# A change to a kernel

A Trainium2 kernel in raw Bass. Each change is traced through the code before it is run; then its result is given, and at the end why.

## The inputs

From the reference program:

~~~python
kernel_name = 'mk_prb_d1_jaxref_r4_eb16c9'
_drawn_inputs = setup_inputs
def setup_inputs(seed: int=0):
    np.random.seed(seed)
    _w = jnp.asarray
    def _L0_attn_setup():
        import jax, jax.numpy as jnp
        import numpy as np
        D_MODEL = 256
        STATE_DIM = 64
        BATCH = 4
        SEQ_LEN = 1024
        key = jax.random.key(seed)
        k_u, k_B, k_C = jax.random.split(key, 3)
        u = jax.random.normal(k_u, (BATCH, SEQ_LEN, D_MODEL), dtype=jnp.float32)
        log_lambda = jnp.linspace(2.94, 4.6, STATE_DIM, dtype=jnp.float32)
        B_w = jax.random.normal(k_B, (STATE_DIM, D_MODEL), dtype=jnp.float32) / np.sqrt(D_MODEL)
        C_w = jax.random.normal(k_C, (D_MODEL, STATE_DIM), dtype=jnp.float32) / np.sqrt(STATE_DIM)
        D = jnp.ones((D_MODEL,), dtype=jnp.float32)
        return {'u': u, 'log_lambda': log_lambda, 'B_w': B_w, 'C_w': C_w, 'D': D}
    _L0_attn_in = _L0_attn_setup()
    def _L0_ffn_setup():
        import jax, jax.numpy as jnp
        import numpy as np
        B, S, D, E, F = (4, 512, 256, 8, 1024)
        MIN_CAPACITY = 4
        def _make_waff():
            g = D // E
            scale = E / D
            w = np.zeros((E, D), np.float32)
            for i in range(E):
                w[i, i * g:(i + 1) * g] = scale
            return jnp.asarray(w)
        key = jax.random.key(seed)
        ks = jax.random.split(key, 6)
        inputs = jax.random.normal(ks[0], (B, S, D), dtype=jnp.float32)
        W1 = jax.random.normal(ks[1], (E, D, F), dtype=jnp.float32) * (1.0 / np.sqrt(D))
        b1 = jnp.zeros((E, F), dtype=jnp.float32)
        W2 = jax.random.normal(ks[2], (E, F, D), dtype=jnp.float32) * (1.0 / np.sqrt(F))
        b2 = jnp.zeros((E, D), dtype=jnp.float32)
        return {'inputs': inputs, 'waff': _make_waff(), 'W1': W1, 'b1': b1, 'W2': W2, 'b2': b2, 'affinity_threshold': jnp.float32(0.5)}
    _L0_ffn_in = _L0_ffn_setup()
    _d = {'L0_attn_u': _L0_attn_in['u'], 'L0_attn_log_lambda': _L0_attn_in['log_lambda'], 'L0_attn_B_w': _L0_attn_in['B_w'], 'L0_attn_C_w': _L0_attn_in['C_w'], 'L0_attn_D': _L0_attn_in['D'], 'L0_ffn_waff': _L0_ffn_in['waff'], 'L0_ffn_W1': _L0_ffn_in['W1'], 'L0_ffn_b1': _L0_ffn_in['b1'], 'L0_ffn_W2': _L0_ffn_in['W2'], 'L0_ffn_b2': _L0_ffn_in['b2'], 'L0_ffn_affinity_threshold': _L0_ffn_in['affinity_threshold']}
    _x0 = _d['L0_attn_u']
    _d['L0_attn_u'] = jax.random.normal(jax.random.fold_in(jax.random.key(seed), 1), (16, 512, 256), dtype=_x0.dtype)
    del _x0
    return _d
def setup_inputs(seed=0):
    import zlib
    import numpy as np
    out = dict(_drawn_inputs(seed))
    spreads = {'L0_attn_D': (1.0, 0.2), 'L0_ffn_b1': (0.0, 0.302), 'L0_ffn_b2': (0.0, 0.1)}
    factors = {}
    for name, (base, spread) in spreads.items():
        noise = np.random.default_rng([zlib.crc32(name.encode()), seed]).standard_normal(out[name].shape)
        drawn = base * np.exp(spread * noise) if base else spread * noise
        out[name] = jnp.asarray(drawn.astype(out[name].dtype))
    for name, factor in factors.items():
        out[name] = (out[name] * factor).astype(out[name].dtype)
    return out
~~~

## The kernel

This version passes the check below. Parts that the changes do not touch are left out, as marked.

~~~python
import concourse.bass as bass
from concourse import mybir
from contextlib import ExitStack
F32 = mybir.dt.float32
F16 = mybir.dt.float16
I32 = mybir.dt.int32
ACT = mybir.ActivationFunctionType
ALU = mybir.AluOpType
AX = mybir.AxisListType
P = 128
def moe_ssm_kernel(nc, u, log_lambda, B_w, C_w, D_w, waff, W1, b1, W2, b2, threshold, out, xn_dram, base_dram, num_dram):
    B, S, D = u.shape
    N = B_w.shape[0]
    E, _, F = W1.shape
    Q = S // P
    T = B * Q
    TE = T * E
    TOKENS = B * S
    K = D // P
    C = F // P
    W = 2 * P
    NT = TOKENS // W + E - 1
    NS = 2 * NT
    PAIRS = B // 2
    UW = K * F
    NE = N + E
    QD = Q * D
    assert N == 64 and B * E == P and K * F == C * D and PAIRS == E and NT % 2 == 1
    EPS = 1e-5
    XS = 2.0 ** 11
    NEAR = -(2.0 ** -25)
    UNITS = 2 * E
    LATE = 4
    EARLY = UNITS - LATE
    PEEL = 10
    u_v = u.rearrange("b (p q) d -> p b (q d)", q=Q)
    xn_v = xn_dram.rearrange("(b p q) d -> p b (q d)", p=P, q=Q)
    base_v = base_dram.rearrange("(b p q) d -> p b (q d)", p=P, q=Q)
    out_rows = out.rearrange("b s d -> (b s) d")
    w1_v = W1.rearrange("e (k p) f -> e p k f", p=P)
    w2_v = W2.rearrange("e (c p) d -> e p c d", p=P)
    bmax_rows = num_dram.rearrange("(r m) c -> r (m c)", m=2)[8:9, :]
    with ExitStack() as ctx:
        def sb(name, cols, dt=F32, rows=P):
            return ctx.enter_context(nc.sbuf_tensor(name, [rows, cols], dt))
        def sem(name):
            return ctx.enter_context(nc.semaphore(name))
        def part(t, off, n):
            return t[:, off:off + n]
        area = sb("area", 4 * E * UW // 2)
        ring = sb("ring", 4 * UW)
        work = sb("work", 10 * QD)
        ident = sb("ident", P)
        ones = sb("ones", P)
# ... lines 55 to 61 left out
        c_bc = sb("c_bc", D)
        b1t = sb("b1t", E * C)
        gelu_b = sb("gelu_b", E * C)
        lam = sb("lam", 4)
        lam_c = lam[:, 3:4]
        small = sb("small", 96)
        bmax = sb("bmax", 2 * E)
        rstd = sb("rstd", T)
        exps = sb("exps", UNITS, I32)
        exp_h = sb("exp_h", E, I32)
        tmp_i = sb("tmp_i", 2 * E, I32)
        wnorm = sb("wnorm", E)
        thr_bc = sb("thr_bc", 1)
        wsum = sb("wsum", UNITS + 2)
        wmax = sb("wmax", UNITS)
        scale_w = sb("scale_w", UNITS)
        inv_in = sb("inv_in", E)
        h_scale = sb("h_scale", E)
        inv_out = sb("inv_out", E)
        tri16 = sb("tri16", P, F16)
        ones16 = sb("ones16", P, F16)
        rc16 = sb("rc16", E, F16)
        w9 = sb("w9", E + 1)
        end9 = sb("end9", E + 1)
        tile_expert = sb("tile_expert", NT, I32)
        idx_x = sb("idx_x", 8, I32)
        idx_b = sb("idx_b", 8, I32)
        bits = sb("bits", 8, I32)
        search, cnt = small[:, 64:72], small[:, 72:80]
        area16 = area[:, :].bitcast(F16)
        HALF16 = 2 * E * UW
        def high(e, w, off, n):
            return area16[:, w * HALF16 + e * 2 * UW + off:w * HALF16 + e * 2 * UW + off + n]
        def low(e, w, off, n):
            return area16[:, w * HALF16 + e * 2 * UW + UW + off:w * HALF16 + e * 2 * UW + UW + off + n]
        def xn_(b):
            return part(area, b // 2 * 4 * QD + b % 2 * QD, QD)
        def xu_(b):
            return part(area, b // 2 * 4 * QD + 2 * QD + b % 2 * QD, QD)
        def xn_cols(i):
            return part(area, i * 4 * QD, 2 * QD)
        def xu_cols(i):
            return part(area, i * 4 * QD + 2 * QD, 2 * QD)
        TG = T // 4
        PLANE = TG * NS // 2
# ... lines 107 to 124 left out
        def twice(x):
            return x.bitcast(F16).rearrange("p (t two) -> p t two", two=2)
# ... lines 127 to 143 left out
        def late_at(n):
            return part(area, (UNITS - 1) * UW, UW) if n % 2 == 0 else raw_late
        def raw_at(n):
            return {14: g_bc, 15: part(area, (UNITS - 1) * UW, UW)}.get(n, raw[n % 4])
# ... lines 148 to 155 left out
        HW = C * W
        h32 = part(ring, 0, HW)
        hpar = [part(ring, HW, HW), part(ring, 2 * HW, HW)]
        hhi = [x[:, 0:HW // 2].bitcast(F16) for x in hpar]
# ... lines 160 to 166 left out
        def psum(name, cols):
            return ctx.enter_context(nc.psum_tensor(name, [P, cols], F32))
# ... lines 169 to 172 left out
        ps_num = psum("ps_num", TE)
        ps_g = psum("ps_g", TE)
        ps_bu = [ps_bu0, ps_bu1]
        AFF_AT = TE - 1
        ps_h = [ps_t[:, 0:512], ps_t[:, 512:1024], ps_y[:, 0:512], ps_y[:, 512:1024]]
        CQ = C // 4
        QW = CQ * W
        ps_x = [ps_num, ps_g]
        ps_o = ps_bu
        s = {n: sem(n) for n in (
            "p_early", "p_late", "consts", "pe_const", "dve_const", "act_const", "lam_exp",
            "x_in0", "x_in1", "x_in2", "x_in3", "x_in4", "x_in5", "x_in6", "x_in7", "x_in8",
            "w_in0", "w_in1", "w_in2", "w_in3", "w_late0", "w_late1",
            "ve_ok", "std", "rstd_ok", "xn_ok", "xt_ok", "xt_out", "bu_ok", "scan_ok", "num_ok", "y_ok", "dx_ok", "base_ok",
            "xn_out0", "xn_out1", "xn_out2", "xn_out3", "xn_out4", "xn_out5", "xn_out6", "xn_out7",
            "base_out0", "base_out1", "base_out2", "base_out3", "base_out4", "base_out5", "base_out6", "base_out7",
            "wsum_ok", "bound_ok", "wscale_ok", "whi_ok", "wlo_ok", "g_pe", "g_out", "c_ok", "b1_ok",
            "low_ok", "dve_chain", "r_pool", "bmax_ok", "bmax_out", "bmax_in", "bmax_used", "scales_ok",
            "xnorm_ok", "xroot_ok", "gelu_ok", "aff_ok", "affsum_ok", "rows_t", "aff_t", "rows_ok", "oh_ok", "counts_ok", "exp_ok", "counts_used", "tiles_ok", "sig_ok", "cap_ok",
            "search", "key_hi_ok", "hi_found", "key_lo_ok", "lo_found", "places_ok", "plane_used", "idx_ok",
            "kept_ok", "kept_t", "kept_read", "slots_ok", "kept_inv", "mask_ok",
            "gx0", "gx1", "gb0", "gb1", "sc0", "sc1", "ix", "ib", "gates", "cleared",
            "f_xt", "f_xhi", "f_xlo", "f_h", "f_gelu", "f_hhi", "f_hlo", "f_y", "f_yr", "f_ym", "f_o")}
        def zero_out(i):
            return [ps_t[:, S:S + 2 * D], ps_g[:, 0:2 * D], ps_bu0[:, 0:2 * D], ps_bu1[:, 0:2 * D]][i]
        block = ctx.enter_context(nc.Block())
        w_in = [s[f"w_in{n}"] for n in range(4)]
        base_out = [s[f"base_out{n}"] for n in range(8)]
        xn_out = [s[f"xn_out{n}"] for n in range(8)]
        def wait(eng, sm, v):
            if not (isinstance(v, int) and v <= 0):
                eng.wait_ge(sm, v)
        def every_q(x, q):
            return x.rearrange("n (p q) -> n q p", q=Q)[:, q, :]
        def unit(n):
            return n % E, n // E
        SUMS = (1, 2, 3, 4, 6, 7, 8, 9, 10, 11, 12, 14)
        HIGHS = (3, 4, 5, 6, 7, 8, 9, 11, 12, 13, 14, 15)
        def xn_free(eng, i):
            eng.wait_ge(xn_out[i], 16)
            eng.wait_ge(s["dx_ok"], 2 * (2 * i + 2))
            eng.wait_ge(s["xt_ok"], K * (2 * i + 2))
        def home_free(eng, n):
            if n >= EARLY:
                eng.wait_ge(s["kept_inv"], 1)
            if n % 2 == 1:
                eng.wait_ge(base_out[n // 2], 16)
            elif n < EARLY:
                xn_free(eng, n // 2)
        @block.sync
        def _(sp):
            def u_in(i):
                sp.dma_start(xu_cols(i).rearrange("p (b c) -> p b c", b=2), u_v[:, 2 * i:2 * i + 2, :]).then_inc(s[f"x_in{i + 1}"], 16)
# ... lines 226 to 239 left out
            def xn_store(i):
                sp.wait_ge(s["xn_ok"], 2 * i + 2)
                sp.dma_start(xn_v[:, 2 * i:2 * i + 2, :], xn_cols(i).rearrange("p (b c) -> p b c", b=2)).then_inc(xn_out[i], 16)
            def base_store(i):
                sp.wait_ge(s["base_ok"], 2 * i + 2)
                sp.dma_start(base_v[:, 2 * i:2 * i + 2, :], xu_cols(i).rearrange("p (b c) -> p b c", b=2)).then_inc(base_out[i], 16)
# ... lines 246 to 301 left out
        def _(pool):
            g = nc.gpsimd
            link_n = [0]
            def link(ins):
                link_n[0] += 1
                ins.then_inc(s["r_pool"], 1)
                pool.wait_ge(s["r_pool"], link_n[0])
# ... lines 309 to 325 left out
            def gate(before):
                wait(pool, s["gates"], before)
                g.tensor_tensor(cnt[:, 5:6], ones[:, 0:1], ones[:, 0:1], ALU.add).then_inc(s["gates"], 1)
            pool.wait_ge(s["p_late"], 4 * 16)
            for b in range(B):
# ... lines 331 to 339 left out
                last.then_inc(s["dx_ok"], 1)
            pool.wait_ge(s["sig_ok"], 1)
            cap, whole, over = small[:, 21:22], small[:, 17:18], small[:, 18:19]
            link(g.tensor_scalar(cap, small[:, 18:19], float(S), None, ALU.mult))
# ... lines 344 to 346 left out
            link(g.tensor_tensor(cap, whole, over, ALU.subtract))
            g.tensor_scalar(cap, cap, 4.0, float(S), ALU.max, ALU.min).then_inc(s["cap_ok"], 1)
            for i in range(8):
                pool.wait_ge(xn_out[i], 16)
# ... lines 351 to 363 left out
            def is_tile(j):
                return not isinstance(j, int) or 0 <= j < NT
# ... lines 366 to 380 left out
            def out_and_base(t_out, t_base, ro, rb, gate_no):
# ... lines 382 to 385 left out
                if is_tile(t_base):
                    g.tensor_copy(idx_b[:, 2 * rb:2 * rb + 2], idx_all[:, bass.ds(t_base * 2, 2)]).then_inc(s["ib"], 1)
                if is_tile(t_out):
                    for h in range(2):
# ... lines 390 to 404 left out
            def step(m, r, gate_no):
                if is_tile(m):
                    gate_no = rows_in(m, r, gate_no)
                return out_and_base(m - 7, m - 5, (r + 1) % 4, (r + 3) % 4, gate_no)
# ... lines 409 to 424 left out
            for p in range(2):
                pool.wait_ge(sc[p], 32 * ((NT + 1 - p) // 2))
        @block.scalar
        def _(act):
# ... lines 429 to 437 left out
            def deviation(i):
                cols = slice(2 * i * Q, (2 * i + 2) * Q)
                act.wait_ge(s["ve_ok"], i + 1)
                a.activation(rstd[:, cols], ve[:, cols], ACT.Sqrt).then_inc(s["std"], 1)
            def normal(b):
                act.wait_ge(s["rstd_ok"], b // 2 + 1)
                for q in range(Q):
                    t = b * Q + q
                    last = a.activation(xn_(b)[:, q * D:(q + 1) * D], xu_(b)[:, q * D:(q + 1) * D], ACT.Identity,
                                        scale=rstd[:, t:t + 1], bias=nmr[:, t:t + 1])
                last.then_inc(s["xn_ok"], 1)
            def turned(b):
                for k in range(K):
                    act.wait_ge(s["xt_ok"], K * b + k + 1)
                    wait(act, s["bu_ok"], b - 1)
                    a.copy(xnt[b % 2][:, k, :], ps_t[:, k * S:(k + 1) * S]).then_inc(s["xt_out"], 1)
            def weight_sum(n, junk):
                act.wait_ge(w_in[n % 4], 16 * (n // 4 + 1))
                wait(act, s["wsum_ok"], n)
                a.activation(junk, raw_at(n), ACT.Abs, accum_out=wsum[:, n:n + 1]).then_inc(s["wsum_ok"], 1)
            def high_part(n, src):
                e, w = unit(n)
                act.wait_ge(s["wscale_ok"], min(n, EARLY) + 1)
                if n == UNITS - 1:
                    act.wait_ge(s["wlo_ok"], n)
                home_free(act, n)
                a.activation(high(e, w, 0, UW), src, ACT.Copy, scale=scale_w[:, n:n + 1]).then_inc(s["whi_ok"], 1)
            def zero_rows(i):
                act.wait_ge(s["g_pe"], (7, 7, 7, 8)[i])
                act.wait_ge(s["wsum_ok"], EARLY + 2)
                a.copy(g_bc[:, 2 * i * D:(2 * i + 2) * D], zero_out(i)).then_inc(s["g_out"], 1)
# ... lines 469 to 472 left out
            act.wait_ge(s["p_early"], 4 * 16)
            a.activation(lam[0:N, 1:2], lam[0:N, 0:1], ACT.Exp, scale=-1.0).then_inc(s["lam_exp"], 1)
            for b in range(B):
                if b % 2 == 0 and b // 2 + 1 < PAIRS:
# ... lines 477 to 481 left out
                if b == 1:
                    act.wait_ge(s["b1_ok"], 1)
                    a.activation(small[:, 0:E], ps_g[:, 0:E], ACT.Sqrt).then_inc(s["act_const"], 1)
                    a.activation(gelu_b[:, :], b1t[:, :], ACT.Gelu).then_inc(s["gelu_ok"], 1)
                if b == 13:
                    act.wait_ge(s["xnorm_ok"], 1)
                    a.activation(sq0, xnorm, ACT.Sqrt).then_inc(s["xroot_ok"], 1)
                if b in HIGHS:
                    high_part(HIGHS.index(b), raw_at(HIGHS.index(b)))
                if b in SUMS:
                    weight_sum(SUMS.index(b), junk)
            a.activation(small[:, 62:63], lam_c, ACT.Exp)
            act.wait_ge(s["aff_ok"], 1)
            a.activation(signs, aff, ACT.Copy, accum_out=small[:, 16:17]).then_inc(s["affsum_ok"], 1)
            act.wait_ge(s["rows_t"], 1)
            a.copy(a_rows, ps_t[:, 0:S]).then_inc(s["rows_ok"], 1)
            act.wait_ge(s["aff_t"], 1)
            a.activation(small[:, 20:21], ps_num[:, AFF_AT:AFF_AT + 1], ACT.Exp, scale=-1.0 / (TOKENS * E), bias=thr_bc[:, :]).then_inc(s["exp_ok"], 1)
            a.activation(small[:, 62:63], lam_c, ACT.Gelu)
            act.wait_ge(s["dx_ok"], 2 * B)
# ... lines 502 to 504 left out
            def then(ins):
                chain[0] += 1
                ins.then_inc(s["search"], 1)
                act.wait_ge(s["search"], chain[0])
            def find(keys, digits, found, between):
                for n in range(digits):
                    then(a.activation(signs, keys, ACT.Sign, bias=bias, accum_out=total))
                    then(a.activation(above, total, ACT.Sign, bias=shift))
                    last = a.activation(bias, above, ACT.Identity, scale=-(2.0 ** (digits - 2 - n)), bias=bias)
                    if n < digits - 1:
                        then(last)
                        if between:
                            between(n)
                last.then_inc(found, 1)
            def second_half(n):
                if n == 4:
                    split_x(0, 0)
                    zero_rows(0)
                    zero_rows(1)
                if n == 5:
                    act.wait_ge(s["scales_ok"], 1)
                    step(0, 0)
                    zero_rows(2)
                    zero_rows(3)
                if n == 7:
                    step(1, 1)
                if n == 10:
                    step(2, 0)
            def split_x(j, p):
                act.wait_ge(s["f_xt"], j + 1)
                if not (isinstance(j, int) and j < 2):
                    act.wait_ge(s["f_h"], (j - 1) * 4)
                a.activation(xhi[p].rearrange("p k t -> p (k t)"), ps_x[p][:, 0:K * W], ACT.Copy,
                             scale=XS).then_inc(s["f_xhi"], 1)
            def hidden(j, between=None):
                e = act.value_load(tile_expert[0:1, bass.ds(j, 1)], min_val=0, max_val=E - 1)
                for qt in range(4):
                    act.wait_ge(s["f_h"], j * 4 + (1 + qt))
                    if not (isinstance(j, int) and j < 1):
                        act.wait_ge(s["f_hlo"], (j - 1) * 4 + (1 + qt))
                    for c in range(qt * CQ, (qt + 1) * CQ):
                        ins = a.activation(h32[:, c * W:(c + 1) * W], ps_h[qt][:, c % CQ * W:(c % CQ + 1) * W], ACT.Gelu,
                                           bias=b1t[:, bass.ds(e * C + c, 1)], scale=inv_in[:, bass.ds(e, 1)])
                    ins.then_inc(s["f_gelu"], 1)
                    if qt == 1 and between:
                        between()
            def step(j, p):
                if isinstance(j, int) and j == 0:
                    hidden(0, lambda: split_x(1, 1))
                elif isinstance(j, int) and j in (4, 5):
                    hidden(j)
                    split_x(j + 1, 1 - p)
                else:
                    split_x(j + 1, 1 - p)
                    hidden(j)
                if isinstance(j, int) and 4 <= j < 4 + LATE:
                    n = EARLY + j - 4
                    act.wait_ge(s[f"w_late{n % 2}"], 16 * ((n - EARLY) // 2 + 1))
                    high_part(n, late_at(n))
            act.wait_ge(s["key_hi_ok"], 1)
            find(key_hi, 14, s["hi_found"], None)
            act.wait_ge(s["key_lo_ok"], 1)
            find(key_hi, 16, s["lo_found"], second_half)
            for j in range(3, PEEL):
                step(j, j % 2)
            with act.Fori(PEEL // 2, NT // 2) as i:
                for p in range(2):
                    step(i * 2 + p, p)
            hidden(NT - 1)
        @block.tensor
        def _(pe):
            t = nc.tensor
            pe.wait_ge(s["consts"], 1)
            def turn(b):
                pe.wait_ge(s["xn_ok"], b + 1)
                for k in range(K):
                    wait(pe, s["xt_out"], K * (b - 1) + k + 1)
                    for q in range(Q):
                        last = t.transpose(every_q(ps_t[:, k * S:(k + 1) * S], q),
                                           xn_(b)[:, q * D + k * P:q * D + (k + 1) * P], ident[:])
                    last.then_inc(s["xt_ok"], 1)
            turn(0)
            pe.wait_ge(s["p_early"], 4 * 16)
            for k in range(K):
                t.transpose(ps_bu1[:, k * N:(k + 1) * N], st_b[:, k * P:(k + 1) * P], ident[0:N, 0:N])
            for k in range(K):
                t.transpose(ps_bu1[0:N, 128 + k * P:128 + (k + 1) * P], st_c[:, k, :], ident[:])
# ... lines 592 to 594 left out
            def states_in(b):
                pe.wait_ge(s["xt_out"], K * (b + 1))
                wait(pe, s["scan_ok"], b - 1)
                for k in range(K):
                    last = t.matmul(ps_bu[b % 2][0:NE, :], bwk[:, k, :], xnt[b % 2][:, k, :], start=(k == 0), stop=(k == K - 1))
                last.then_inc(s["bu_ok"], 1)
            def routed(b):
                pe.wait_ge(s["scan_ok"], b + 1)
                for q in range(Q):
                    last = t.transpose(ps_num[:, q * P + b * E:q * P + (b + 1) * E], every_q(hs[b % 2][N:NE, :], q),
                                       ident[N:NE, N:NE])
                last.then_inc(s["num_ok"], 1)
            def states_out(b):
                pe.wait_ge(s["scan_ok"], b + 1)
                wait(pe, s["base_ok"], b)
                for q in range(Q):
                    last = t.matmul(ps_y[:, q * D:(q + 1) * D], every_q(hs[b % 2][0:N, :], q), ct[0:N, :],
                                    start=True, stop=True)
                last.then_inc(s["y_ok"], 1)
            def constants():
                pe.wait_ge(s["p_late"], 4 * 16)
                t.matmul(ps_g[:, 128:128 + D], ones[0:E, :], st_b2, start=True, stop=True)
                t.transpose(ps_g[:, 384:384 + E * C], st_b1, ident[0:E * C, 0:E * C])
                for k in range(K):
                    last = t.matmul(ps_g[:, 0:E], ones[:], watsq[:, k * E:(k + 1) * E], start=(k == 0), stop=(k == K - 1))
                last.then_inc(s["pe_const"], 1)
            def bound(n, dst):
                return t.matmul(dst, wsum[:, n:n + 1].to_broadcast([P, P]), ident[:], start=True, stop=True)
# ... lines 623 to 639 left out
            def zero_row(e):
                n = E + e
                pe.wait_ge(w_in[n % 4], 16 * (n // 4 + 1))
                pe.wait_ge(s["gelu_ok"], 1)
                if e == 2:
                    pe.wait_ge(s["wscale_ok"], EARLY)
                if e == 4:
                    pe.wait_ge(s["counts_used"], 1)
                for c in range(C):
                    last = t.matmul(zero_out(e // 2)[:, e % 2 * D:(e % 2 + 1) * D],
# ... lines 650 to 654 left out
            routed(B - 1)
            pe.wait_ge(s["aff_ok"], 1)
            pe.wait_ge(s["xt_out"], K * B)
            for q in range(Q):
                last = t.transpose(every_q(ps_t[:, 0:S], q), aff[:, q * P:(q + 1) * P], ident[:])
            last.then_inc(s["rows_t"], 1)
            pe.wait_ge(s["affsum_ok"], 1)
            t.matmul(ps_num[:, AFF_AT:AFF_AT + 1], ones[:], small[:, 16:17], start=True, stop=True).then_inc(s["aff_t"], 1)
            states_out(B - 2)
            zero_row(2)
            def tokens_of(g):
                pe.wait_ge(s["places_ok"], g + 1)
                pe.wait_ge(s["exp_ok"], 1)
                for i in range(TG):
                    last = t.matmul(ps_num[:, g * NS:(g + 1) * NS], lo16[g][:, i, :], planes[g][:, i, :],
                                    start=(i == 0), stop=(i == TG - 1))
                last.then_inc(s["plane_used"], 1)
            pe.wait_ge(s["oh_ok"], 1)
            pe.wait_ge(s["consts"], 2)
            pe.wait_ge(s["scan_ok"], B)
            t.matmul(ps_bu0[:, 0:E], tri16[:], rc16[:], start=True, stop=True)
            t.matmul(ps_bu1[:, 0:E], ones16[:], rc16[:], start=True, stop=True).then_inc(s["counts_ok"], 1)
            states_out(B - 1)
            zero_row(3)
# ... lines 679 to 685 left out
            def kept_rows():
                pe.wait_ge(s["kept_ok"], 1)
                for q in range(Q):
                    last = t.transpose(ps_num[:, q * P:(q + 1) * P], every_q(eq_rows, q), ident[:])
                last.then_inc(s["kept_t"], 1)
            def late_bounds():
                pe.wait_ge(s["wsum_ok"], UNITS)
                for n in range(EARLY, UNITS):
                    last = bound(n, ps_g[:, (n - EARLY) * P:(n - EARLY + 1) * P])
                last.then_inc(s["bound_ok"], 1)
            def kept_slots():
                for i in range(T):
                    if i % TG == 0:
                        pe.wait_ge(s["slots_ok"], i // TG + 1)
                    last = t.matmul(ps_num[:, 0:NS], lo16[i // TG][:, i % TG, :], planes[i // TG][:, i % TG, :], start=(i == 0), stop=(i == T - 1))
                last.then_inc(s["kept_inv"], 1)
            gx = [s["gx0"], s["gx1"]]
            def rows_t(j, p, k):
                pe.wait_ge(gx[p], k * 32 + 32)
                if not (isinstance(j, int) and j < 2):
                    pe.wait_ge(s["f_xlo"], j - 1)
                for kk in range(K):
                    for h in range(2):
                        last = t.transpose(ps_x[p][:, kk * W + h * P:kk * W + (h + 1) * P],
                                           xg[p][:, h * D + kk * P:h * D + (kk + 1) * P], ident[:])
                last.then_inc(s["f_xt"], 1)
            def up_weights(j):
                e = pe.value_load(tile_expert[0:1, bass.ds(j, 1)], min_val=0, max_val=E - 1)
                return pe.snap(e * (2 * UW))
            def up(j, p, w0, between=None):
                pe.wait_ge(s["f_xlo"], j + 1)
                for qt in range(4):
                    if not (isinstance(j, int) and j < 1):
                        pe.wait_ge(s["f_gelu"], (j - 1) * 4 + (1 + qt))
                    for c in range(qt * CQ, (qt + 1) * CQ):
                        dst = ps_h[qt][:, c % CQ * W:(c % CQ + 1) * W]
                        for k in range(K):
# ... lines 723 to 726 left out
                            last = t.matmul(dst, wl, xhi[p][:, k, :], start=False, stop=(k == K - 1))
                    last.then_inc(s["f_h"], 1)
                    if qt == 1 and between:
                        between()
# ... lines 731 to 753 left out
            pe.wait_ge(s["tiles_ok"], 1)
            pe.wait_ge(s["wlo_ok"], E)
            def step(j, p, k):
                first = j if isinstance(j, int) else PEEL
                if first == 3:
                    pe.wait_ge(s["f_xlo"], 4)
                    late_bounds()
                if first not in (0, 4, 5):
                    rows_t(j + 1, 1 - p, k + p)
                if first == 0:
                    pe.wait_ge(s["rows_ok"], 1)
                    pe.wait_ge(s["base_ok"], B)
                    pe.wait_ge(s["g_out"], 1)
                    def second_rows():
                        pe.wait_ge(s["g_out"], 2)
                        rows_t(1, 1, 0)
                    up(0, 0, first_weights, second_rows)
                else:
                    up(j, p, up_weights(j))
                if first == 4:
                    pe.wait_ge(s["wscale_ok"], EARLY + 1)
                    rows_t(5, 1, 2)
                    kept_rows()
                if first == 5:
                    pe.wait_ge(s["mask_ok"], 1)
                    rows_t(6, 0, 3)
                if first > 0:
                    down(j - 1, 1 - p)
                if first == 4:
                    pe.wait_ge(s["kept_read"], 1)
                    kept_slots()
# ... lines 785 to 795 left out
        def _(dve):
            v = nc.vector
            link_n = [0]
            def link(ins):
                link_n[0] += 1
                ins.then_inc(s["dve_chain"], 1)
                dve.wait_ge(s["dve_chain"], link_n[0])
            def power_of_two(dst, src, n, exps):
                link(v.tensor_scalar(exps, src.bitcast(I32), 23, None, ALU.logical_shift_right))
                link(v.tensor_scalar(exps, exps, -1.0, 268.0, ALU.mult, ALU.add))
                link(v.tensor_scalar(exps, exps, 250.0, 4.0, ALU.min, ALU.max))
                link(v.tensor_scalar(dst.bitcast(I32), exps, 23, None, ALU.logical_shift_left))
            def moments(b):
                dve.wait_ge(s[f"x_in{b}" if b < 2 else f"x_in{b // 2 + 1}"], 16)
                for q in range(Q):
                    c = (b * Q + q) * 6
                    last = v.bn_stats(stats[:, c:c + 6], xu_(b)[:, q * D:(q + 1) * D])
                return last
            def variance(i):
                c0, c1 = 2 * i * Q, (2 * i + 2) * Q
                for c in range(c0, c1):
                    last = v.bn_aggr(mv[:, 2 * c:2 * c + 2], stats[:, c * 6:(c + 1) * 6])
                link(last)
                v.tensor_scalar(ve[:, c0:c1], mv[:, 2 * c0:2 * c1].rearrange("p (t m) -> p t m", m=2)[:, :, 1],
                                EPS, None, ALU.add).then_inc(s["ve_ok"], 1)
            def rstd_of(i):
                c0, c1 = 2 * i * Q, (2 * i + 2) * Q
                r_, v_, n_ = rstd[:, c0:c1], ve[:, c0:c1], newt[:, c0:c1]
                dve.wait_ge(s["ve_ok"], i + 1)
                dve.wait_ge(s["std"], i + 1)
                link(v.reciprocal(r_, r_))
                link(v.scalar_tensor_tensor(out=n_, in0=r_, scalar=-0.5, in1=r_, op0=ALU.mult, op1=ALU.mult))
                link(v.tensor_tensor(n_, n_, v_, ALU.mult))
                link(v.scalar_tensor_tensor(out=r_, in0=n_, scalar=1.5, in1=r_, op0=ALU.add, op1=ALU.mult))
                v.scalar_tensor_tensor(out=nmr[:, c0:c1], in0=mv[:, 2 * c0:2 * c1].rearrange("p (t m) -> p t m", m=2)[:, :, 0],
                                       scalar=-1.0, in1=r_, op0=ALU.mult, op1=ALU.mult).then_inc(s["rstd_ok"], 1)
            def states(b):
                dve.wait_ge(s["bu_ok"], b + 1)
                wait(dve, s["y_ok"], b - 1)
                v.tensor_tensor_scan(hs[b % 2][0:NE, :], lam_c[0:NE, :].to_broadcast([NE, S]), ps_bu[b % 2][0:NE, :], 0.0,
                                     ALU.mult, ALU.add).then_inc(s["scan_ok"], 1)
            def add_y(b):
                dve.wait_ge(s["y_ok"], b + 1)
                dve.wait_ge(s["dx_ok"], 2 * b + 2)
                v.tensor_tensor(xu_(b), ps_y[:, :], xu_(b), ALU.add).then_inc(s["base_ok"], 1)
            def scale_from(n, count, sums):
                m, ex = wmax[:, n:n + count], exps[:, n:n + count]
                link(v.tensor_reduce(m, sums.rearrange("p (n c) -> p n c", c=P), AX.X, ALU.max))
                link(v.tensor_scalar(ex, m.bitcast(I32), 23, None, ALU.logical_shift_right))
                link(v.tensor_scalar(ex, ex, -1.0, 268.0, ALU.mult, ALU.add))
                link(v.tensor_scalar(ex, ex, 250.0, 4.0, ALU.min, ALU.max))
                v.tensor_scalar(scale_w[:, n:n + count].bitcast(I32), ex, 23, None,
                                ALU.logical_shift_left).then_inc(s["wscale_ok"], 1)
            def weight_scales(n):
                dve.wait_ge(s["bound_ok"], n + 1)
                scale_from(n, 1, ps_g[:, 0:P])
            def late_scales():
                dve.wait_ge(s["bound_ok"], EARLY + 1)
                scale_from(EARLY, LATE, ps_g[:, 0:LATE * P])
            def low_part(n, src):
                e, w = unit(n)
                dve.wait_ge(s["whi_ok"], n + 1)
                home_free(dve, n)
                v.scalar_tensor_tensor(out=low(e, w, 0, UW), in0=src, scalar=scale_w[:, n:n + 1], in1=high(e, w, 0, UW),
                                       op0=ALU.mult, op1=ALU.subtract).then_inc(s["wlo_ok"], 1)
            late_order = (12, 14, 13, 15)
            def largest(n):
                dve.wait_ge(w_in[n % 4], 16 * (n // 4 + 1))
                dve.wait_ge(s["wsum_ok"], EARLY + list(late_order).index(n))
                v.tensor_reduce(wsum[:, n:n + 1], raw_at(n), AX.X, ALU.max, apply_absolute_value=True).then_inc(s["wsum_ok"], 1)
            def te(x):
                return x.rearrange("p (t e) -> p t e", e=E)
            def et(x):
                return x.rearrange("p (e t) -> p t e", e=E)
            def bt_(x):
                return x.rearrange("p (t a) -> p t a", a=1).to_broadcast([P, T, E])
            def be_(x):
                return x.rearrange("p (a e) -> p a e", a=1).to_broadcast([P, T, E])
# ... lines 874 to 889 left out
            def setup():
                dve.wait_ge(s["pe_const"], 2)
                v.tensor_copy(c_bc[:, :], ps_g[:, 128:128 + D])
                v.tensor_copy(b1t[:, :], ps_g[:, 384:384 + E * C]).then_inc(s["b1_ok"], 1)
                dve.wait_ge(s["b1_ok"], 1)
                v.tensor_reduce(bmax[:, 0:E], b1t[:, :].rearrange("p (e c) -> p e c", c=C), AX.X, ALU.max,
                                apply_absolute_value=True).then_inc(s["bmax_ok"], 1)
            def w_norms():
                dve.wait_ge(s["act_const"], 1)
                link(v.tensor_scalar(small[:, 8:16], small[:, 0:8], 1e-30, None, ALU.max))
                link(v.reciprocal(small[:, 24:32], small[:, 8:16]))
                v.tensor_tensor(small[:, 32:40], small[:, 24:32], ps_g[:, 0:E], ALU.mult).then_inc(s["dve_const"], 1)
                dve.wait_ge(s["dve_const"], 2)
                link(v.tensor_tensor(small[:, 8:16], small[:, 0:8], small[:, 32:40], ALU.add))
                link(v.tensor_scalar(wnorm[:, :], small[:, 8:16], 0.5, None, ALU.mult))
            def square_norms():
                var = mv[:, :].rearrange("p (b q m) -> p b q m", q=Q, m=2)[:, :, :, 1]
                link(v.tensor_tensor(newt[:, :], rstd[:, :], rstd[:, :], ALU.mult))
                v.tensor_tensor(xnorm.rearrange("p (q b) -> p b q", q=Q), newt[:, :].rearrange("p (b q) -> p b q", q=Q), var,
                                ALU.mult).then_inc(s["xnorm_ok"], 1)
            def norms():
                dve.wait_ge(s["xroot_ok"], 1)
                dve.wait_ge(s["xnorm_ok"], 1)
                link(v.tensor_scalar(sq1, sq0, 1e-30, None, ALU.max))
                link(v.reciprocal(ratio, sq1))
                link(v.tensor_tensor(sq1, ratio, xnorm, ALU.mult))
                link(v.tensor_tensor(ratio, sq1, sq0, ALU.add))
                link(v.tensor_scalar(xnorm, ratio, 0.5 * float(D) ** 0.5, None, ALU.mult))
            def denominators():
                link(v.tensor_tensor(te(den), bt_(xnorm), be_(wnorm[:, :]), ALU.mult))
                link(v.tensor_scalar(den, den, 1e-9, None, ALU.add))
                weight_scales(SUMS.index(B - 2))
                link(v.reciprocal(rden, den))
# ... lines 923 to 953 left out
            dve.wait_ge(s["num_ok"], B)
            v.tensor_tensor(aff, ps_num[:, 0:TE], rden, ALU.mult).then_inc(s["aff_ok"], 1)
            dve.wait_ge(s["aff_ok"], 1)
            link(v.tensor_reduce(rowmax, te(aff), AX.X, ALU.max))
            link(v.tensor_tensor(te(gap), te(aff), bt_(rowmax), ALU.subtract))
            dve.wait_ge(s["exp_ok"], 1)
            link(v.tensor_scalar(small[:, 17:18], small[:, 20:21], 1.0, None, ALU.add))
            v.reciprocal(small[:, 18:19], small[:, 17:18]).then_inc(s["sig_ok"], 1)
            link(v.scalar_tensor_tensor(out=te(pick), in0=te(gap), scalar=NEAR, in1=be_(order),
                                        op0=ALU.is_ge, op1=ALU.mult))
            link(v.tensor_reduce(best, te(pick), AX.X, ALU.max))
            dve.wait_ge(s["rows_ok"], 1)
            cap = small[:, 21:22]
            link(v.tensor_scalar(eq_rows, a_rows, 0.0, 0.0, ALU.is_ge, ALU.add, accum_out=cnt[:, 2:3]))
            dve.wait_ge(s["cap_ok"], 1)
            sign, kth, kneg = small[:, 22:23], small[:, 23:24], small[:, 17:18]
            link(v.tensor_tensor(kneg, cnt[:, 2:3], cap, ALU.is_lt))
# ... lines 971 to 980 left out
            so_far = scan_e.rearrange("p (e t) -> p e t", e=E)[:, :, T - 1]
            v.tensor_copy(rc16[:], so_far).then_inc(s["oh_ok"], 1)
            add_y(B - 2)
            dve.wait_ge(s["key_hi_ok"], 1)
            link(v.tensor_scalar(key_i, eq_rows.bitcast(I32), 0xFFFF, None, ALU.bitwise_and))
            v.tensor_copy(low_half, key_i).then_inc(s["low_ok"], 1)
            dve.wait_ge(s["counts_ok"], 1)
            n_e, t_incl, adj, tiles_e = small[:, 0:8], small[:, 24:32], small[:, 32:40], small[:, 48:56]
            link(v.tensor_copy(end9[:, 1:E + 1], ps_bu1[:, 0:E]))
# ... lines 990 to 997 left out
            link(v.tensor_tensor(n_e, ps_bu0[:, 0:E], w9[:, 0:E], ALU.subtract))
            v.scalar_tensor_tensor(out=adj, in0=adj, scalar=float(W), in1=n_e, op0=ALU.mult, op1=ALU.add).then_inc(s["counts_used"], 1)
            dve.wait_ge(s["counts_used"], 1)
            link(v.tensor_tensor(pos4.rearrange("p (e t) -> p e t", e=E), scan_e.rearrange("p (e t) -> p e t", e=E),
                                 adj.rearrange("p (e a) -> p e a", a=1).to_broadcast([P, E, T]), ALU.add))
# ... lines 1003 to 1007 left out
            def both(x):
                return x.rearrange("p (t a) -> p t a", a=1).to_broadcast([P, T, 2])
# ... lines 1010 to 1013 left out
            def pairs(x):
                return x.rearrange("p t (j two) -> p t j two", two=2)
            def of(x, n):
                return x.rearrange("p t (a two) -> p t a two", a=1).to_broadcast([P, TG, n // 2, 2])
            def places(g):
                def row(n):
                    return iota16[:, 0:n].rearrange("p (a j two) -> p a j two", a=1, two=2).to_broadcast([P, TG, n // 2, 2])
# ... lines 1021 to 1023 left out
                if g == 3:
                    dve.wait_ge(s["rows_t"], 1)
                    dve.wait_ge(s["affsum_ok"], 1)
                link(v.tensor_tensor(pairs(planes[g]), row(NS), of(hi16[:, cols, :], NS), ALU.is_equal))
                if g == 0:
# ... lines 1029 to 1052 left out
            link(v.tensor_scalar(te_f, te_f, float(E - 1), None, ALU.min))
            v.tensor_copy(tile_expert[:, :], te_f).then_inc(s["tiles_ok"], 1)
            def kept():
                dve.wait_ge(s["lo_found"], 1)
# ... lines 1057 to 1072 left out
            def kept_places():
                dve.wait_ge(s["kept_t"], 1)
                v.tensor_tensor(te(gap), te(ps_num[:, 0:S]), et(oh), ALU.mult).then_inc(s["kept_read"], 1)
                dve.wait_ge(s["kept_read"], 1)
                link(v.tensor_reduce(kept_tok.rearrange("p (b q) -> p q b", q=Q), gap.rearrange("p (q b e) -> p q b e", q=Q, e=E),
                                     AX.X, ALU.add))
                link(v.tensor_copy(mtok16, both(kept_tok)))
                dve.wait_ge(s["plane_used"], 4)
                for i in range(4):
                    v.tensor_tensor(pairs(planes[i]), pairs(planes[i]), of(mtok16[:, i * TG:(i + 1) * TG, :], NS),
                                    ALU.mult).then_inc(s["slots_ok"], 1)
            def kept_mask():
                dve.wait_ge(s["kept_inv"], 1)
                dve.wait_ge(s["idx_ok"], 1)
                v.tensor_scalar(mask_slot, ps_num[:, 0:NS], 0.5, None, ALU.is_ge).then_inc(s["mask_ok"], 1)
            def tile_scales():
                ex_in = exps[:, 0:E]
                link(v.tensor_scalar(tmp_i[:, 0:E], ex_in, -1.0, 254.0 - 11.0, ALU.mult, ALU.add))
                link(v.tensor_scalar(tmp_i[:, 0:E], tmp_i[:, 0:E], 1.0, None, ALU.max))
                v.tensor_scalar(inv_in[:, :].bitcast(I32), tmp_i[:, 0:E], 23, None, ALU.logical_shift_left).then_inc(s["scales_ok"], 1)
                dve.wait_ge(s["scales_ok"], 1)
                link(v.scalar_tensor_tensor(out=small[:, 48:56], in0=inv_in[:, :], scalar=float(D) * 2.0 ** 15 * XS,
                                            in1=bmax[:, E:2 * E], op0=ALU.mult, op1=ALU.add))
                power_of_two(h_scale[:, :], small[:, 48:56], E, exp_h[:, :])
            def out_scales(e0, e1, scaled):
                dve.wait_ge(s["wscale_ok"], scaled)
                t_ = tmp_i[:, e0:e1]
                link(v.scalar_tensor_tensor(out=t_, in0=exps[:, E + e0:E + e1], scalar=-1.0, in1=exp_h[:, e0:e1],
                                            op0=ALU.mult, op1=ALU.subtract))
                link(v.tensor_scalar(t_, t_, 381.0, None, ALU.add))
                link(v.tensor_scalar(t_, t_, 1.0, 254.0, ALU.max, ALU.min))
                link(v.tensor_scalar(inv_out[:, e0:e1].bitcast(I32), t_, 23, None, ALU.logical_shift_left))
            gb = [s["gb0"], s["gb1"]]
            sc = [s["sc0"], s["sc1"]]
            def x_low(j, p):
                dve.wait_ge(s["f_xhi"], j + 1)
                v.scalar_tensor_tensor(out=xlo[p].rearrange("p k t -> p (k t)"), in0=ps_x[p][:, 0:K * W], scalar=XS,
                                       in1=xhi[p].rearrange("p k t -> p (k t)"), op0=ALU.mult,
                                       op1=ALU.subtract).then_inc(s["f_xlo"], 1)
            def h_parts(j, p):
                e = dve.value_load(tile_expert[0:1, bass.ds(j, 1)], min_val=0, max_val=E - 1)
                for qt in range(4):
                    cs = slice(qt * QW, (qt + 1) * QW)
                    dve.wait_ge(s["f_gelu"], j * 4 + (1 + qt))
                    if qt == 0 and not (isinstance(j, int) and j < 2):
                        dve.wait_ge(s["f_y"], j - 1)
                    v.tensor_scalar(hhi[p][:, cs], h32[:, cs], h_scale[:, bass.ds(e, 1)], None,
                                    ALU.mult).then_inc(s["f_hhi"], 1)
                    dve.wait_ge(s["f_hhi"], j * 4 + (1 + qt))
                    v.scalar_tensor_tensor(out=hlo[p][:, cs], in0=h32[:, cs], scalar=h_scale[:, bass.ds(e, 1)],
                                           in1=hhi[p][:, cs], op0=ALU.mult, op1=ALU.subtract).then_inc(s["f_hlo"], 1)
            halves = [slice(h * D, (h + 1) * D) for h in range(2)]
            def drained(j, p):
                e = dve.value_load(tile_expert[0:1, bass.ds(j, 1)], min_val=0, max_val=E - 1)
                dve.wait_ge(s["f_y"], j + 1)
                if not (isinstance(j, int) and j < 2):
                    dve.wait_ge(s["f_o"], j - 1)
                for hs_ in halves:
                    last = v.scalar_tensor_tensor(out=yr[p][:, hs_], in0=ps_o[p][:, hs_], scalar=inv_out[:, bass.ds(e, 1)],
                                                  in1=g_bc[:, bass.ds(e * D, D)], op0=ALU.mult, op1=ALU.subtract)
                last.then_inc(s["f_yr"], 1)
            def result(j, p, k):
                dve.wait_ge(s["f_yr"], j + 1)
                dve.wait_ge(gb[p], k * 32 + 32)
                for h, hs_ in enumerate(halves):
                    last = v.scalar_tensor_tensor(out=yr[p][:, hs_], in0=yr[p][:, hs_],
                                                  scalar=mask_slot[:, bass.ds(j * 2 + h, 1)], in1=bg[p][:, hs_],
                                                  op0=ALU.mult, op1=ALU.add)
                last.then_inc(s["f_ym"], 1)
                dve.wait_ge(s["f_ym"], j + 1)
                if not (isinstance(k, int) and k == 0):
                    dve.wait_ge(sc[p], k * 32)
                v.tensor_tensor(og[p].rearrange("p (h d) -> p h d", h=2), yr[p].rearrange("p (h d) -> p h d", h=2),
                                c_bc[:, :].rearrange("p (a d) -> p a d", a=1).to_broadcast([P, 2, D]),
                                ALU.add).then_inc(s["f_o"], 1)
            def step(j, p, k):
                x_low(j + 1, 1 - p)
                h_parts(j, p)
                if isinstance(j, int) and j < 4 + LATE:
                    low_part(EARLY + j - 4, late_at(EARLY + j - 4))
                result(j - 3, 1 - p, k - 2 + p)
                drained(j - 1, 1 - p)
            def zero_sum():
                dve.wait_ge(s["g_out"], PAIRS // 2)
                t_ = part(work, 2 * TE, 4 * D)
                link(v.tensor_tensor(t_, g_bc[:, 0:4 * D], g_bc[:, 4 * D:8 * D], ALU.add))
                link(v.tensor_tensor(t_[:, 0:2 * D], t_[:, 0:2 * D], t_[:, 2 * D:4 * D], ALU.add))
                link(v.tensor_tensor(t_[:, 0:D], t_[:, 0:D], t_[:, D:2 * D], ALU.add))
                v.tensor_tensor(c_bc[:, :], c_bc[:, :], t_[:, 0:D], ALU.add).then_inc(s["c_ok"], 1)
                dve.wait_ge(s["c_ok"], 1)
# ... lines 1163 to 1185 left out
            h_parts(3, 1)
            dve.wait_ge(s["f_yr"], 2)
            out_scales(E // 2, E, EARLY + 1)
            kept_places()
# ... lines 1190 to 1210 left out
_INS = ["L0_attn_u", "L0_attn_log_lambda", "L0_attn_B_w", "L0_attn_C_w", "L0_attn_D", "L0_ffn_waff",
        "L0_ffn_W1", "L0_ffn_b1", "L0_ffn_W2", "L0_ffn_b2", "L0_ffn_affinity_threshold"]
def kernel(**inputs):
# ... lines 1214 to 1218 left out
    for name in _INS:
# ... lines 1220 to 1223 left out
        args.append(nc.dram_tensor(name, a.shape, F32, kind="ExternalInput").ap())
    shape = inputs["L0_attn_u"].shape
    out = nc.dram_tensor("out", shape, F32, kind="ExternalOutput").ap()
    rows = [shape[0] * shape[1], shape[2]]
    xn = nc.dram_tensor("xn_rows", rows, F32).ap()
    base = nc.dram_tensor("base_rows", rows, F32).ap()
    num = nc.dram_tensor("router_rows", [shape[0] * inputs["L0_ffn_waff"].shape[0], shape[1]], F32).ap()
# ... lines 1231 to 1234 left out
~~~

## The check

Each version is built for the chip and then run in the instruction-level simulator with its race detector on. The run must end, and the outputs must be finite and agree with the reference within bounds. A version can fail by a data race, a semaphore race, a deadlock, NaN or inf, wrong values, a read of memory that it has not written, or a refusal by the build. The simulator fills memory that was never written with NaN and refuses most reads of bytes that still belong to an earlier tile.

## Change 1, to the kernel above

~~~diff
--- before.py
+++ after.py
@@ -33,6 +33,7 @@
     LATE = 4
     EARLY = UNITS - LATE
     PEEL = 10
+    BOTH = 3
     u_v = u.rearrange("b (p q) d -> p b (q d)", q=Q)
     xn_v = xn_dram.rearrange("(b p q) d -> p b (q d)", p=P, q=Q)
     base_v = base_dram.rearrange("(b p q) d -> p b (q d)", p=P, q=Q)
@@ -77,6 +78,7 @@
         scale_w = sb("scale_w", UNITS)
         inv_in = sb("inv_in", E)
         h_scale = sb("h_scale", E)
+        h_act = sb("h_act", 4 * E)
         inv_out = sb("inv_out", E)
         tri16 = sb("tri16", P, F16)
         ones16 = sb("ones16", P, F16)
@@ -188,7 +190,7 @@
             "base_out0", "base_out1", "base_out2", "base_out3", "base_out4", "base_out5", "base_out6", "base_out7",
             "wsum_ok", "bound_ok", "wscale_ok", "whi_ok", "wlo_ok", "g_pe", "g_out", "c_ok", "b1_ok",
             "low_ok", "dve_chain", "r_pool", "bmax_ok", "bmax_out", "bmax_in", "bmax_used", "scales_ok",
-            "xnorm_ok", "xroot_ok", "gelu_ok", "aff_ok", "affsum_ok", "rows_t", "aff_t", "rows_ok", "oh_ok", "counts_ok", "exp_ok", "counts_used", "tiles_ok", "sig_ok", "cap_ok",
+            "xnorm_ok", "xroot_ok", "gelu_ok", "aff_ok", "affsum_ok", "rows_t", "aff_t", "rows_ok", "oh_ok", "counts_ok", "exp_ok", "counts_used", "tiles_ok", "sig_ok", "cap_ok", "h_act_ok",
             "search", "key_hi_ok", "hi_found", "key_lo_ok", "lo_found", "places_ok", "plane_used", "idx_ok",
             "kept_ok", "kept_t", "kept_read", "slots_ok", "kept_inv", "mask_ok",
             "gx0", "gx1", "gb0", "gb1", "sc0", "sc1", "ix", "ib", "gates", "cleared",
@@ -536,7 +538,7 @@
                     act.wait_ge(s["f_h"], (j - 1) * 4)
                 a.activation(xhi[p].rearrange("p k t -> p (k t)"), ps_x[p][:, 0:K * W], ACT.Copy,
                              scale=XS).then_inc(s["f_xhi"], 1)
-            def hidden(j, between=None):
+            def hidden(j, p, between=None):
                 e = act.value_load(tile_expert[0:1, bass.ds(j, 1)], min_val=0, max_val=E - 1)
                 for qt in range(4):
                     act.wait_ge(s["f_h"], j * 4 + (1 + qt))
@@ -546,17 +548,22 @@
                         ins = a.activation(h32[:, c * W:(c + 1) * W], ps_h[qt][:, c % CQ * W:(c % CQ + 1) * W], ACT.Gelu,
                                            bias=b1t[:, bass.ds(e * C + c, 1)], scale=inv_in[:, bass.ds(e, 1)])
                     ins.then_inc(s["f_gelu"], 1)
+                    if not isinstance(j, int) or j >= BOTH:
+                        act.wait_ge(s["f_y"], j - 1)
+                        act.wait_ge(s["f_gelu"], j * 4 + (1 + qt))
+                        cs = slice(qt * QW, (qt + 1) * QW)
+                        a.activation(hhi[p][:, cs], h32[:, cs], ACT.Copy, scale=h_act[:, bass.ds(e * 4 + qt, 1)]).then_inc(s["f_hhi"], 1)
                     if qt == 1 and between:
                         between()
             def step(j, p):
                 if isinstance(j, int) and j == 0:
-                    hidden(0, lambda: split_x(1, 1))
+                    hidden(0, 0, lambda: split_x(1, 1))
                 elif isinstance(j, int) and j in (4, 5):
-                    hidden(j)
+                    hidden(j, p)
                     split_x(j + 1, 1 - p)
                 else:
                     split_x(j + 1, 1 - p)
-                    hidden(j)
+                    hidden(j, p)
                 if isinstance(j, int) and 4 <= j < 4 + LATE:
                     n = EARLY + j - 4
                     act.wait_ge(s[f"w_late{n % 2}"], 16 * ((n - EARLY) // 2 + 1))
@@ -565,12 +572,13 @@
             find(key_hi, 14, s["hi_found"], None)
             act.wait_ge(s["key_lo_ok"], 1)
             find(key_hi, 16, s["lo_found"], second_half)
+            act.wait_ge(s["h_act_ok"], 1)
             for j in range(3, PEEL):
                 step(j, j % 2)
             with act.Fori(PEEL // 2, NT // 2) as i:
                 for p in range(2):
                     step(i * 2 + p, p)
-            hidden(NT - 1)
+            hidden(NT - 1, 0)
         @block.tensor
         def _(pe):
             t = nc.tensor
@@ -1094,6 +1102,8 @@
                 link(v.scalar_tensor_tensor(out=small[:, 48:56], in0=inv_in[:, :], scalar=float(D) * 2.0 ** 15 * XS,
                                             in1=bmax[:, E:2 * E], op0=ALU.mult, op1=ALU.add))
                 power_of_two(h_scale[:, :], small[:, 48:56], E, exp_h[:, :])
+                v.tensor_copy(h_act[:, :].rearrange("p (e c) -> p e c", c=4),
+                              h_scale[:, :].rearrange("p (e a) -> p e a", a=1).to_broadcast([P, E, 4])).then_inc(s["h_act_ok"], 1)
             def out_scales(e0, e1, scaled):
                 dve.wait_ge(s["wscale_ok"], scaled)
                 t_ = tmp_i[:, e0:e1]
@@ -1116,8 +1126,9 @@
                     dve.wait_ge(s["f_gelu"], j * 4 + (1 + qt))
                     if qt == 0 and not (isinstance(j, int) and j < 2):
                         dve.wait_ge(s["f_y"], j - 1)
-                    v.tensor_scalar(hhi[p][:, cs], h32[:, cs], h_scale[:, bass.ds(e, 1)], None,
-                                    ALU.mult).then_inc(s["f_hhi"], 1)
+                    if isinstance(j, int) and j < BOTH:
+                        v.tensor_scalar(hhi[p][:, cs], h32[:, cs], h_scale[:, bass.ds(e, 1)], None,
+                                        ALU.mult).then_inc(s["f_hhi"], 1)
                     dve.wait_ge(s["f_hhi"], j * 4 + (1 + qt))
                     v.scalar_tensor_tensor(out=hlo[p][:, cs], in0=h32[:, cs], scalar=h_scale[:, bass.ds(e, 1)],
                                            in1=hhi[p][:, cs], op0=ALU.mult, op1=ALU.subtract).then_inc(s["f_hlo"], 1)
~~~

### Trace

1. The hunks in order:
 - `BOTH = 3`, a build-time constant.
 - `h_act`, a new SBUF buffer of 4*E = 32 fp32 columns, 128 bytes per partition.
 - `h_act_ok`, one more semaphore.
 - `hidden(j, p, between)`: from j = 3, after each quarter's Gelu, ScalarE waits `f_y` and `f_gelu`, writes `hhi[p][:, cs]` from `h32` scaled by `h_act[:, e*4+qt]`, and increments `f_hhi`.
 - Callers pass p; the last call is `hidden(NT - 1, 0)`.
 - ScalarE waits `h_act_ok` >= 1 after the second search.
 - `tile_scales` ends with a VectorE broadcast copy of `h_scale` into `h_act`.
 - `h_parts`: VectorE writes `hhi` and increments `f_hhi` only for j < 3; its `f_hhi` wait and the `hlo` write stay.

2. Sizes. B = 16, S = 512, E = 8, D = 256, F = 1024, so T = 64, C = 8, W = 256, NT = 32 + 7 = 39, CQ = 2, QW = 512. Tiles run 0 to 38; 38 is even, so p = 0 for the last call is right. `Fori(5, 19)` covers tiles 10 to 37.

3. Space. `area` is 131072 bytes, `ring` 32768 and `work` 40960, 204800 together; the Trainium skill (SBUF page) gives about 208 KiB usable, 212992 bytes. The printed small buffers add roughly 4.6 KB, and some allocations are left out, so the total cannot be formed. The growth is 128 bytes. One extra semaphore beside the listed names stays below the 256 on the core, of which some are reserved.

4. Is the new activation legal? Source `h32` fp32 in SBUF, output `hhi` F16 in SBUF, scale a [P,1] column at a register offset. `high_part` already uses `ACT.Copy` with a [P,1] scale into F16, and `hidden` already indexes `b1t[:, bass.ds(e * C + c, 1)]` by register. The greatest index is 7*4+3 = 31, inside 32 columns. Legal.

5. Who writes `h_act` first? `tensor_copy` to "p (e c)" with c = 4 fills all 32 columns; column e*4+qt holds `h_scale[e]`. Its source is finished because `power_of_two` ends in `link`. The first ScalarE read is at tile 3, behind `act.wait_ge(s["h_act_ok"], 1)`. Written before read, and the values match those VectorE used.

6. Could the `h_act_ok` wait hang? `scales_ok`, from the same `tile_scales`, is already awaited by ScalarE at n == 5 of the search, ahead of step 0. What follows it there is `bmax` arithmetic and the copy. No printed line makes it depend on tile 3. No cycle here.

7. Does the ScalarE copy see the Gelu's bytes? At j = 3, qt = 0 it waits `f_gelu` >= 13. `f_gelu` is incremented only in `hidden`, once per quarter, so 13 means that this very quarter ended. At j = 38, qt = 3 the wait is 156 = 39*4. Sound.

8. Overwriting `hhi[p]`: at j = 3, p = 1 the old reader is `down(1)` and the old VectorE reader is `h_parts(1)`. `f_y` >= 2 covers tile 1's `down`, if `f_y` counts tiles as `drained`'s `f_y` >= j+1 says. `f_hlo` >= 9, awaited before the Gelu, covers all eight quarters of tiles 0 and 1. For a middle tile j = 20 the waits are `f_y` >= 19 and `f_hlo` >= 77. The buffer reuse is closed by these waits.

9. `h32` reuse: the next Gelu in a quarter waits `f_hlo` of that quarter one tile earlier, which comes after VectorE's last read; the ScalarE copy precedes VectorE's `hlo` through `f_hhi`. Closed.

10. Does `f_y` >= j-1 deadlock? TensorE step j-1 runs `up(j-1)` and then `down(j-2)`, before `up(j)`. ScalarE has already waited for `f_h` of tile j, so TensorE is past that `down`, and MATMULs complete in program order. VectorE's `hlo` waits on ScalarE's `f_hhi`, which needs `hlo` only of earlier tiles. No cycle in the printed lines.

11. `f_hhi` now has two producers: VectorE makes increments 1 to 12 (tiles 0 to 2), ScalarE the rest. VectorE waits `f_hhi` >= j*4+(1+qt): 9, 10, 11, 12 for tile 2. Can ScalarE's first increment, tile 3 quarter 0, come before VectorE's tenth to twelfth?

12. ScalarE's waits before that increment: `split_x(4, 0)` needs `f_xt` >= 5 and `f_h` >= 12; `hidden(3)` quarter 0 needs `f_h` >= 13 and `f_hlo` >= 9; the copy needs `f_y` >= 2. `f_hlo` >= 9 proves only that tile 2's quarter 0 is split. Quarters 1 to 3 of tile 2 are not covered by it.

13. Does TensorE carry the order? `up(3)` quarter 0 needs `f_xlo` >= 4 and `f_gelu` >= 9. `f_gelu` is ScalarE's own. `late_bounds` needs `wsum_ok` = 16. `down(2)`, which would need tile 2's halves, stands after `up(3)` in step 3. `f_y` >= 2 reaches only `down(1)`. In the order of VectorE's `step`, `x_low(j + 1, 1 - p)` comes before `h_parts(j, p)`, so `f_xlo` >= 4 would say nothing of `h_parts(2)`. VectorE's actual calls for tiles 0 to 2, and those of `largest`, are left out; an `x_low(3)` or a `largest` placed after `h_parts(2)` would supply the order.

14. Following the unordered case: VectorE has finished tile 2 quarter 0 with `f_hhi` = 9. ScalarE, having run all four Gelus of tile 2, ends the search, goes through tile 3 quarter 0 and raises `f_hhi` to 10. VectorE's wait for 10 can then be met by ScalarE's increment instead of its own tensor_scalar. The Trainium skill (VectorE page) warns that a same-engine read after write is not safe without the semaphore, so this wait matters. Five search digits normally give VectorE time, which is timing and not an order.

15. From tile 3 on only ScalarE increments `f_hhi`, so those counts are clean once the handover is past.

16. Weighing: values, buffer reuse and progress hold up. The handover of `f_hhi` between tiles 2 and 3 is the weak place: no printed wait of ScalarE covers VectorE's last three increments, and only the left-out call order could. The forecast is a semaphore race at that handover; the main path to a pass is an unseen order on VectorE that puts `h_parts(2)` ahead of something TensorE awaits before `up(3)`.

Verdict before the run: it fails with a semaphore race (chance of passing: 36 in 100).

### Result

The version failed with a semaphore race.

~~~text
SemaphoreRace: Activation (I-1564) increments semaphore 212:f_hhi from 12 to 13 and is not ordered after DVE (I-9831)'s wait for it >= 10, which can be met by DVE (I-9829) (incremented it to 10) and also by this update: on hardware the wait may pass after either.
~~~

## Trying a fix

Step 12 found it, and step 14 the outcome: ScalarE's increment of `f_hhi` from 12 to 13 is tile 3's first copy, unordered after VectorE's wait for 10, tile 2's quarter 1. The copy needs `f_hlo` >= 12, which follows all three waits; `f_hlo` >= 9 stops too early.

~~~diff
--- before.py
+++ after.py
@@ -552,4 +552,6 @@
                         act.wait_ge(s["f_y"], j - 1)
                         act.wait_ge(s["f_gelu"], j * 4 + (1 + qt))
+                        if isinstance(j, int) and j == BOTH and qt == 0:
+                            act.wait_ge(s["f_hlo"], BOTH * 4)
                         cs = slice(qt * QW, (qt + 1) * QW)
                         a.activation(hhi[p][:, cs], h32[:, cs], ACT.Copy, scale=h_act[:, bass.ds(e * 4 + qt, 1)]).then_inc(s["f_hhi"], 1)
~~~

VectorE raises `f_hlo` to 12 after its waits for `f_hhi` >= 10, 11 and 12, so ScalarE's first increment follows them. Later waits count ScalarE's own ordered increments. The risk is a deadlock, but tile 2's halves need Gelus and a split that ScalarE issued in `step(2, 0)`, and the wait stands after tile 3's first Gelu. VectorE's left-out calls remain the doubt, as does a second hidden fault; neither weighs much. Chance of passing: 88 in 100.

The patched version passed the check.

The run confirms that the handover is ordered, and that the new wait stops nothing; the patched version was not run on a chip. The patch cures the fault: `f_hlo` reaches 12 only after VectorE's tile 2 waits. It gives up one overlap: tile 3's first `hhi` copy on ScalarE, and what follows it there, can no longer run beside VectorE's last `hlo` writes of tile 2. No other printed place needs mending.

## Why change 1 failed

The rule: an increment that can meet a wait which did not count it must be ordered after that wait, or after the increments that the wait counted. Before change 1 VectorE alone incremented `f_hhi` in the printed lines, so its own program order protected these waits.

On a chip (early pass not run), an early increment lets the `hlo` instruction read `hhi` before VectorE's own write lands. The Trainium skill's VectorE page reports such reads stale without the semaphore. Harm is therefore possible, though it needs ScalarE to run far ahead.

The trace in hindsight. The forecast was right. Step 12 decided it, and step 14 followed it to the wait met by the wrong engine.

Step 13 left open whether an unseen `x_low(3)` or `largest` call after `h_parts(2)` supplied the order; the message settles that nothing did. Step 8 rested on how `down` increments `f_y`, which is left out, and step 3 on a partial space sum. The run got past the build, so space did not refuse it. The patched version's pass bears out step 6, which found no hang on `h_act_ok`, since that line is unchanged there. The trace named no second fault, and the patched version's run showed none.

To carry over. When a change hands a counting semaphore's increments from one engine to another at some trip, check that the new producer's first increment is ordered after every wait that the old producer's last increments serve, or after the increments that the wait counts, taking each quarter and not only the first.
